# A change to a kernel

A Trainium2 kernel in raw Bass. Each change is traced through the code before it is run; then its result is given, and at the end why.

## The inputs

From the reference program:

~~~python
kernel_name = 'mk_gnn_preln_d1_gnn_r8_6d69e6'
~~~

The reference program's inputs, by name, type and shape:

~~~text
x: float32 [6250, 64]
src: int32 [200000]
dst: int32 [200000]
edge_attr_8: float32 [200000, 8]
L0_gnn_pp_W1: float32 [64, 64]
L0_gnn_pp_b1: float32 [64]
L0_gnn_pp_W2: float32 [64, 64]
L0_gnn_pp_b2: float32 [64]
L0_gnn_pi_W1: float32 [128, 64]
L0_gnn_pi_b1: float32 [64]
L0_gnn_pi_W2: float32 [64, 64]
L0_gnn_pi_b2: float32 [64]
L0_gnn_pi_W3: float32 [64, 512]
L0_gnn_ii_W1: float32 [64, 64]
L0_gnn_ii_b1: float32 [64]
L0_gnn_ii_W2: float32 [64, 64]
L0_gnn_ii_b2: float32 [64]
~~~

## The kernel

This version passes the check below. Parts that the changes do not touch are left out, as marked.

~~~python
from contextlib import ExitStack
import numpy as np
import concourse.bass as bass
from concourse import mybir
def program(nc, x, src, dst, edge_attr, pp_W1, pp_b1, pp_W2, pp_b2, pi_W1, pi_b1, pi_W2, pi_b2, pi_W3,
            ii_W1, ii_b1, ii_W2, ii_b2, out, u_tab, v_tab, loc_tab):
    f32, i32, u32, bf16 = mybir.dt.float32, mybir.dt.int32, mybir.dt.uint32, mybir.dt.bfloat16
    ALU, ACT, AX = mybir.AluOpType, mybir.ActivationFunctionType, mybir.AxisListType
    N, D = x.shape
    E, NB = edge_attr.shape
    P = 128
    EPS = 1e-5
    NPP = 50
    NP = N // NPP
    PAIRS = NPP // 2
    CHUNKS = [(q, min(4, PAIRS - q)) for q in range(0, PAIRS, 4)]
    NC = len(CHUNKS)
    HALF = 24
    X_CUTS = [0, 8, 24, 50]
    ON_ACT = (5, 6)
    SHARES = (slice(0, 112), slice(112, NP))
    TILES = 4
    GE = P * TILES
    FULL = E // GE
    PART = (E - FULL * GE) // TILES
    NG = FULL + 1
    RB = 4
    RQ = -(-NG // RB)
    W = P // 3
    BW = 512
    NBLK = -(-N // BW)
    F = NB * D
    FC = F // P
    NBT = TILES * NB
    QT = P // TILES
    UR = 8
    VR = 4
    HR = 4
    BR = 8
    BT = 4
    PIECE = 16
# ... lines 42 to 47 stand in the diff
    BATCHES = -(-EPP // SLICE)
# ... lines 49 to 56 stand in the diff
    with ctx:
        def sb(name, shape, dt=f32):
            return ctx.enter_context(nc.sbuf_tensor(name, shape, dt))
        def sem(name):
            return ctx.enter_context(nc.semaphore(name))
        def sems(name, n):
            return [sem(f"{name}{i}") for i in range(n)]
        x_sb = sb("x_sb", [NP, NPP * D])
        basis = sb("basis", [P, NG * NBT])
        src_e = sb("src_e", [P, NG * TILES], i32)
# ... lines 67 to 69 left out
        acc_all = sb("acc_all", [P, NBLK * BW])
        acc = acc_all[0:D + 1, :]
        ident = sb("ident", [P, P])
# ... lines 73 to 77 left out
        spread = sb("spread", [P, NB, D], bf16)
        g_sb = sb("g_sb", [P, FC, D])
        w_out = sb("w_out", [D + 1, D])
        z_bias = sb("z_bias", [P, 1])
# ... lines 82 to 87 stand in the diff
        hot = sb("hot", [P, HR, TILES, W])
        st_sb = sb("st_sb", [P, 2, GE])
        b_parts = sb("b_parts", [P, 2 * PIECE, TILES, QT], bf16)
        b_rest = sb("b_rest", [P, PIECE, TILES, NB])
        bt_sb = sb("bt_sb", [P, BR, P], bf16)
        o_sb = sb("o_sb", [P, 2, FC, GE])
# ... lines 94 to 102 left out
        w1 = sb("w1", [P, P])
        b1col = sb("b1col", [P, 1])
        p2 = sb("p2", [D, D])
        iw1 = sb("iw1", [D, D])
        wraw = sb("wraw", [D, 3, D])
        w3 = sb("w3", [D, D * NB])
# ... lines 109 to 111 left out
        b2col = sb("b2col", [D, 1])
        pb1col = sb("pb1col", [D, 1])
        b2row = sb("b2row", [1, D])
        uvw = sb("uvw", [P, 2, P])
        stats = sb("stats", [NP, 7, NPP])
        rowst = sb("rowst", [RQ, 5, RB])
        span1 = sb("span1", [1, 2])
        ones1 = sb("ones1", [1, P])
        zero1 = sb("zero1", [P, 1])
# ... lines 121 to 134 stand in the diff
        s_ps = [bank[4][:, 0:2 * P], bank[5][:, 0:2 * P]]
        z_ps, t_ps = bank[6][:, 0:2 * P], bank[6][:, 2 * P:2 * P + TILES * D]
        seg_ps = bank[7][0:D + 1, 0:W]
        y_area = bank[7][0:NP, D:D + SLICE * D]
        blk_ps = bank[7][0:D + 1, :]
        x_in = sems("x_in", len(X_CUTS) - 1)
        w1_in = sem("w1_in")
        w2_in = sem("w2_in")
        weights_in = sem("weights_in")
# ... lines 144 to 146 left out
        first = sem("first")
        var_made = sem("var_made")
        sq_done = sem("sq_done")
# ... lines 150 to 155 left out
        ht_ps_ready = sem("ht_ps_ready")
# ... lines 157 to 161 left out
        u_stored = sem("u_stored")
        v_ps_ready = sem("v_ps_ready")
        v_first = sem("v_first")
# ... lines 165 to 171 stand in the diff
        starts_ps = sem("starts_ps")
        flag_ready = sem("flag_ready")
# ... lines 174 to 176 left out
        held = sem("held")
        ld = sems("ld", LD)
# ... lines 179 to 184 stand in the diff
        part1r = sem("part1r")
        part2 = sem("part2_")
        part3 = sem("part3_")
        loc_ready = sem("loc_ready")
        hot_t_ready = sem("hot_t_ready")
        hot_ready = sem("hot_ready")
        s_ready = sem("s_ready")
        st_ready = sem("st_ready")
        turned = sem("turned")
        spread_ready = sem("spread_ready")
        o_ready = sem("o_ready")
# ... lines 196 to 221 left out
        def nodes_of(c):
            q0, n = CHUNKS[c]
# ... lines 224 to 230 stand in the diff
            return range(SLICE * b, min(SLICE * b + SLICE, EPP))
        def has(g):
            return 0 <= g < NG
        @block.sync
        def _(sp):
            xv = x.rearrange("(p i) d -> p (i d)", i=NPP)
            for k, (lo, hi) in enumerate(zip(X_CUTS, X_CUTS[1:])):
                for some in SHARES:
                    sp.dma_start(x_sb[some, lo * D:hi * D], xv[some, lo * D:hi * D]).then_inc(x_in[k], 16)
            edges = edge_attr[0:FULL * GE, :].rearrange("(g p j) b -> p g (j b)", p=P, j=TILES)
            bv = basis[:, :].rearrange("p (g f) -> p g f", f=NBT)
            ids = lambda of: of[0:FULL * GE].rearrange("(g p j) -> p g j", p=P, j=TILES)
            src_to = src_e[:, :].rearrange("p (g j) -> p g j", j=TILES)
            dst_to = dst_e.rearrange("p (g j) -> p g j", j=TILES)
            rest = lambda of: of[FULL * GE:E].rearrange("(p j) -> p j", j=TILES)
# ... lines 246 to 258 stand in the diff
                "(b q e) -> q b e", b=RB - 1, e=GE)).then_inc(rows_in, 16)
            sp.dma_start(dst_raw[0:FULL - whole, RB - 1, :], dst[whole * GE:FULL * GE].rearrange(
# ... lines 261 to 276 stand in the diff
            v_v = v_tab.rearrange("(p i) w d -> p i (w d)", i=NPP)
            for c in range(NC):
                i, n = nodes_of(c)
# ... lines 280 to 301 stand in the diff
                    for some in SHARES:
                        sp.dma_start(x_sb[some, lo * D:hi * D], of.rearrange("(p i) d -> p (i d)", i=hi - lo)[some, :]
# ... lines 304 to 306 left out
            def store_early(lo, hi):
                cols = slice(lo * D, hi * D)
# ... lines 309 to 319 stand in the diff
                            load_basis(k)
                        if g == (PIECES - 2) * PIECE:
                            load_last()
                        if g == PIECE // 2:
                            load_x()
                        if g == NG - 6:
                            sp.wait_ge(y_ready, 4)
                            store_early(0, 4 * SLICE)
# ... lines 328 to 340 stand in the diff
                    if k >= 2:
                        load_src(k)
                        load_basis(k)
                    sp.dma_start(dst_to[:, cut_of(k), :], ids(dst)[:, cut_of(k), :]).then_inc(cols_in, 16)
# ... lines 345 to 351 left out
            for b in range(2):
                cols = slice(b * LPP // 2 * D, (b + 1) * LPP // 2 * D)
                sp.wait_ge(y_ready, BATCHES + b + 1)
                for some in SHARES:
                    sp.dma_start(ol[some, cols], x_sb[some, EPP * D:][:, cols]).then_inc(stored, 16)
            sp.wait_ge(stored, 128)
        @block.gpsimd
        def _(pool):
            nc.gpsimd.memset(w1[:], 0.0)
            nc.gpsimd.memset(dst_raw[:, RB - 1, :], N)
            pool.drain().then_inc(padded, 1)
            nc.gpsimd.memset(ident[:], 0.0)
            pool.drain()
# ... lines 365 to 368 left out
            nc.gpsimd.memset(uvw[:], 0.0)
            nc.gpsimd.iota(iota_i[:, 0:1], pattern=[[0, 1]], base=0, channel_multiplier=1)
# ... lines 371 to 403 stand in the diff
                    pool.sem_inc(held, 1)
                    for j in range(TILES):
                        pool.indirect_dma_start(
                            out=u_rows[:, 0, j, :], out_offset=None, in_=u_tab[:, :],
                            in_offset=bass.IndirectOffsetOnAxis(ap=idx_u[:, j:j + 1].bitcast(u32), axis=0),
                        ).then_inc(g_rows, 16)
                        pool.indirect_dma_start(
                            out=v_rows[:, j, :, :].rearrange("p w d -> p (w d)"), out_offset=None, in_=v_lines,
                            in_offset=bass.IndirectOffsetOnAxis(ap=idx_v[:, j:j + 1].bitcast(u32), axis=0),
                        ).then_inc(g_rows, 16)
# ... lines 414 to 419 stand in the diff
            ]:
                act.dma_start(dest, source).then_inc(w2_in, 16)
            act.wait_ge(padded, 1)
            for dest, source in [(w1[0:D, 0:D], pp_W1), (w1[D:P, D:P], pp_W1), (b1col[:], twice(pp_b1))]:
                act.dma_start(dest, source).then_inc(w1_in, 16)
            x3 = x_sb[:, :].rearrange("p (i d) -> p i d", d=D)
            def root(h):
                i = (slice(0, HALF), slice(HALF, NPP))[h]
                act.wait_ge(var_made, h + 1)
                nc.scalar.activation(stats[:, 4, i], stats[:, 3, i], ACT.Sqrt).then_inc(sq_done, 1)
# ... lines 430 to 436 left out
            def relu(c):
                n = CHUNKS[c][1] * NP
                act.wait_ge(ht_ps_ready, c + 1)
                if c >= 2:
                    act.wait_ge(a_ps_ready, c - 1)
                nc.scalar.activation(h_t[:, c % 2, 0:n], bank[c % 2][:, 0:n], ACT.Relu).then_inc(ht_ready, 1)
            def tanh(c):
                q0, n = CHUNKS[c]
                act.wait_ge(a_ps_ready, c + 1)
                nc.scalar.activation(a_t[:, q0 * NP:(q0 + n) * NP], bank[2 + c % 2][:, 0:n * NP], ACT.Tanh,
                                     bias=b1col[:, 0:1]).then_inc(a_ready, 1)
# ... lines 448 to 450 left out
            nc.scalar.copy(wt[:].rearrange("p a d -> p (a d)"), bank[6][0:D, 0:3 * D]).then_inc(wprep_act, 1)
            root(0)
            act.wait_ge(wprep_pe, 2)
            nc.scalar.copy(a12[:].rearrange("p a d -> p (a d)"), bank[6][0:D, 0:2 * D]).then_inc(wprep_act, 1)
            act.wait_ge(wprep_pe, 3)
            nc.scalar.copy(uvw[0:D, 0, :], bank[6][0:D, 128:128 + P])
            nc.scalar.copy(uvw[D:P, 1, :], bank[6][D:P, 128:128 + P]).then_inc(wprep_act, 1)
# ... lines 458 to 468 left out
            for c in range(4, NC):
                relu(c)
                tanh(c - 1)
            tanh(NC - 1)
# ... lines 473 to 486 stand in the diff
                                            ACT.Identity, bias=rowst[:, 4, b:b + 1])
            act.wait_ge(rows_done, 1)
            for c in range(NC + 1):
                if c < NC:
# ... lines 491 to 495 left out
                if c == RB - 1:
                    act.drain().then_inc(loc_made, 1)
                if c == 1:
                    act.wait_ge(wprep_pe, 4)
                    nc.scalar.copy(s_bias[:], bank[6][:, 0:1])
                    nc.scalar.copy(w3t[:], bank[7][0:D, :]).then_inc(wprep_act, 1)
# ... lines 502 to 510 stand in the diff
            def tanh_z(r):
                return nc.scalar.activation(tt_sb[:, r, :], z_ps, ACT.Tanh, bias=z_bias[:, 0:1])
            def copy_t(r):
                return nc.scalar.copy(t_sb[:, r, :, 0:D].rearrange("p (h q) c -> p q h c", h=2),
                                      t_ps.rearrange("p (q h c) -> p q h c", q=2, h=2))
            def copy_st(r):
                tiles = st_sb[:, r, :].rearrange("p (a q j e) -> p j q a e", a=TILES, q=2, j=2)
                for j in range(2):
                    part = slice(j * D, (j + 1) * D)
                    for h in range(2):
                        last = nc.scalar.activation(tiles[h * D:(h + 1) * D, j], s_ps[r][part].rearrange(
                            "p (q a e) -> p q a e", q=2, a=TILES), ACT.Identity, bias=s_bias[part, 0:1])
# ... lines 523 to 533 stand in the diff
                        if g >= 2:
                            act.wait_ge(t_ps_ready, g - 1)
                        tanh_z(g % 2).then_inc(tt_ready, 1)
                        act.wait_ge(t_ps_ready, g + 1)
# ... lines 538 to 543 stand in the diff
                    copy_st(0)
                    act.drain().then_inc(g_st, 1)
# ... lines 546 to 550 left out
        def _(dve):
            x3 = x_sb[:, :].rearrange("p (i d) -> p i d", d=D)
            def bn_stats(i):
# ... lines 554 to 561 stand in the diff
                nc.vector.tensor_tensor(stats[:, 2, i], bn[:, i, 2], bn[:, i, 5], ALU.add)
                dve.drain()
                nc.vector.scalar_tensor_tensor(out=stats[:, 1, i], in0=stats[:, 1, i], scalar=0.25,
                                               in1=stats[:, 1, i], op0=ALU.mult, op1=ALU.mult)
                nc.vector.tensor_scalar(stats[:, 2, i], stats[:, 2, i], 1.0 / D, EPS, ALU.mult, ALU.add)
                dve.drain()
                nc.vector.tensor_tensor(stats[:, 3, i], stats[:, 2, i], stats[:, 1, i], ALU.add).then_inc(var_made, 1)
                nc.vector.tensor_scalar(stats[:, 0, i], stats[:, 0, i], 0.5, None, ALU.mult)
            def scale(h):
                i = (slice(0, HALF), slice(HALF, NPP))[h]
                dve.wait_ge(sq_done, h + 1)
                nc.vector.reciprocal(stats[:, 5, i], stats[:, 4, i])
                dve.drain()
                nc.vector.scalar_tensor_tensor(out=stats[:, 6, i], in0=stats[:, 0, i], scalar=-1.0,
                                               in1=stats[:, 5, i], op0=ALU.mult, op1=ALU.mult).then_inc(scales, 1)
            def norm(c):
                i, n = nodes_of(c)
                wide = [NP, n, D]
                nc.vector.tensor_tensor(xn[:, i, :], x3[:, i, :], stats[:, 0, i].unsqueeze(2).to_broadcast(wide),
                                        ALU.subtract)
                dve.drain()
                nc.vector.tensor_tensor(xn[:, i, :], xn[:, i, :], stats[:, 5, i].unsqueeze(2).to_broadcast(wide),
                                        ALU.mult).then_inc(normed_v, 1)
            def u_copy(c):
                i, n = nodes_of(c)
                dve.wait_ge(u_ps_ready, c + 1)
                nc.vector.tensor_copy(u_out[:, i, :], bank[4 + c % 2][0:NP, 0:n * D].rearrange(
                    "p (i d) -> p i d", d=D)).then_inc(u_ready, 1)
            dve.wait_ge(x_in[0], 32)
# ... lines 591 to 604 stand in the diff
            norm(4)
            dve.wait_ge(consts, 1)
            nc.vector.tensor_copy(ident_b[:], ident[:])
            nc.vector.tensor_copy(iota_p[:, 0:1], iota_i[:, 0:1])
            nc.vector.tensor_scalar(iota_i[:, 1:2], iota_i[:, 0:1], NB - 1, None, ALU.bitwise_and)
            dve.drain()
# ... lines 611 to 614 left out
            dve.drain()
# ... lines 616 to 619 left out
            dve.drain()
            nc.vector.tensor_scalar(rowst[:, 2, :], rowst[:, 0, :], float(N - W), None, ALU.min)
            u_copy(1)
            dve.drain()
# ... lines 624 to 626 left out
            dve.drain()
            nc.vector.tensor_reduce(
                out=rowst[FULL - (RB - 1) * RQ:FULL - (RB - 1) * RQ + 1, 1, RB - 1:RB],
                in_=dst_raw[FULL - (RB - 1) * RQ:FULL - (RB - 1) * RQ + 1, RB - 1, 0:E - FULL * GE],
                axis=AX.X, op=ALU.max)
            dve.drain()
# ... lines 633 to 645 left out
            dve.drain()
            nc.vector.tensor_scalar(span1[:, 1:2], span1[:, 1:2], float(EARLY), float(W), ALU.is_lt, ALU.mult)
            dve.drain()
            nc.vector.tensor_tensor(span1[:, 0:1], span1[:, 0:1], span1[:, 1:2], ALU.max)
            dve.drain()
            nc.vector.tensor_scalar(fast[:], span1[:, 0:1], float(W), None, ALU.is_lt).then_inc(flag_ready, 1)
            nc.vector.tensor_copy(base_row[:], bank[2][0:1, 0:NG]).then_inc(base_read, 1)
            dve.wait_ge(flag_ready, 1)
            is_fast = dve.value_load(fast[0:1, 0:1], min_val=0, max_val=1)
            def v_less(c):
                n = 2 * CHUNKS[c][1]
                dve.wait_ge(v_first, c + 1)
# ... lines 658 to 674 stand in the diff
                    st_sb[:, r, :].rearrange("p (j e) -> p j e", j=TILES).unsqueeze(2).to_broadcast(
                        [P, TILES, FC, P]),
                    spread_ps[:, :, :].rearrange("p j (c e) -> p j c e", c=FC), ALU.mult)
            def span_of(k):
                return min(PIECE, NG - k * PIECE)
# ... lines 680 to 686 left out
            def split_first(k):
                dve.wait_ge(ld[k % LD], ld_count(k))
                if k == PIECES - 1:
                    dve.wait_ge(last_in, 32)
                if k >= 2:
                    dve.wait_ge(turned, (k - 1) * (PIECE // BT))
                nc.vector.tensor_copy(parts_of(k)[:, :, :, 0:NB], basis_of(k)).then_inc(part1, 1)
# ... lines 694 to 697 left out
            def split_second(k):
                dve.wait_ge(part1r, k + 1)
                nc.vector.tensor_copy(parts_of(k)[:, :, :, NB:2 * NB], rest_of(k)).then_inc(part2, 1)
            def split_third(k):
                dve.wait_ge(part2, k + 1)
                nc.vector.tensor_tensor(parts_of(k)[:, :, :, 2 * NB:3 * NB], rest_of(k),
                                        parts_of(k)[:, :, :, NB:2 * NB], ALU.subtract).then_inc(part3, 1)
            def turn(m):
                g = m * BT
                dve.wait_ge(part3, g // PIECE + 1)
# ... lines 708 to 719 left out
            def pick_t(g):
                dve.wait_ge(loc_in[g % VR], 16 * (g // VR + 1))
                if g >= 2:
                    dve.wait_ge(s_ready, g - 1)
                nc.vector.tensor_scalar(hot_t[:, g % 2, :], loc_bc[0:3 * W, g % VR, :], iota_p[0:3 * W, 0:1], None,
                                        ALU.is_equal).then_inc(hot_t_ready, 1)
# ... lines 726 to 730 left out
            with dve.If(is_fast):
# ... lines 732 to 738 left out
                for n in STEPS:
# ... lines 740 to 779 left out
                    if has(n - 1):
                        g = n - 1
                        dve.wait_ge(st_ready, g + 1)
# ... lines 783 to 785 left out
                        products(g % 2).then_inc(o_ready, 1)
                dve.wait_ge(acc_done, NG)
                dve.drain().then_inc(acc_ready, 1)
            with dve.Else():
                for k in range(PIECES - LD, PIECES):
                    dve.wait_ge(ld[k % LD], ld_count(k))
                dve.wait_ge(last_in, 32)
                dve.wait_ge(cols_in, 16 * (PIECES + 1))
                dve.wait_ge(acc_zero, 1)
                dve.sem_inc(g_seg, 1)
                with dve.Fori(0, NG) as g:
# ... lines 797 to 806 left out
                    dve.drain()
                    nc.vector.tensor_scalar(idx_v[:], dcur[:], float(N - 1), None, ALU.min).then_inc(g_idx, 1)
                    nc.vector.tensor_tensor(left, values, parts[:, :, 0:NB], ALU.subtract)
                    dve.drain()
                    nc.vector.tensor_copy(parts[:, :, NB:2 * NB], left)
                    dve.drain()
                    nc.vector.tensor_tensor(parts[:, :, 2 * NB:3 * NB], left, parts[:, :, NB:2 * NB], ALU.subtract)
                    dve.drain()
# ... lines 815 to 817 left out
                    for w in (2, 1):
                        dve.drain()
# ... lines 820 to 825 left out
                    with dve.Fori(0, NBLK) as blk:
# ... lines 827 to 831 left out
                        dve.drain()
# ... lines 833 to 836 left out
                        dve.drain()
                dve.drain().then_inc(acc_ready, 1)
# ... lines 839 to 847 left out
        def _(pe):
            TWICE = (slice(0, D), slice(D, P))
            def transposes(c):
# ... lines 851 to 861 left out
                last.then_inc(ht_ps_ready, 1)
# ... lines 863 to 879 left out
            def u_rows_of(c):
# ... lines 881 to 885 left out
                layer2(c, 0, bank[4 + c % 2]).then_inc(u_ps_ready, 1)
            def v_rows_of(c):
# ... lines 888 to 894 stand in the diff
            last.then_inc(wprep_pe, 1)
            pe.wait_ge(wprep_act, 1)
            for k in range(2):
# ... lines 898 to 908 stand in the diff
            layer1(1)
            transposes(2)
            for c in range(3, NC + 2):
                if c < NC:
# ... lines 913 to 927 left out
            pe.wait_ge(weights_in, 16 * N_WEIGHTS)
# ... lines 929 to 949 left out
            pe.wait_ge(loc_made, 1)
            pe.wait_ge(wprep_act, 5)
            pe.wait_ge(u_ready, NC)
            for a in range(TILES):
                for b in range(RB):
                    n = min(RQ, NG - b * RQ)
                    last = nc.tensor.matmul(bank[4 + a][:, b * RQ:b * RQ + n], loc_rows[0:n, b, a, :],
                                            ident_b[0:n, 0:n], start=True, stop=True)
            last.then_inc(loc_ps, 1)
# ... lines 959 to 964 stand in the diff
                    return u >= lag
                return not last_pass or n + u - lag < NG
            def sum_v(u):
                for q in range(2):
                    for j in range(2):
                        tile = 2 * q + j
                        nc.tensor.matmul(
                            s_ps[u % 2][TWICE[j], q * P:(q + 1) * P].rearrange("k (a e) -> k a e", a=TILES),
                            v_win[:, u % VR, :],
                            hot_t[:, u % 2, :].rearrange("w (a t e) -> w t a e", a=TILES, t=TILES)[:, tile],
                            start=(q == 0), stop=False)
            def place_rows(rows, r, alone):
                for q in range(2):
                    last = nc.tensor.matmul(s_ps[r][:, q * P:(q + 1) * P],
                                            rows[:, 2 * q:2 * q + 2, :].rearrange("p j k -> p (j k)"), ident[:],
                                            start=alone and q == 0, stop=(q == 1))
                return last
# ... lines 982 to 1002 left out
            def y_slice(to, sums):
                for part in (slice(0, D), slice(D, NP)):
                    last = nc.tensor.matmul(to[part, :], sums[:, part], w_out[:], start=True, stop=True)
                return last
            def y_early(b, r):
                i = slices_of(b)
                for k in i[2 * r:2 * r + 2]:
# ... lines 1010 to 1028 stand in the diff
                    if of(2):
                        pe.wait_ge(o_ready, seen(2))
                    spread_basis((u - 1) % BR).then_inc(spread_ready, 1)
                if of(2):
                    pe.wait_ge(o_ready, seen(2))
                    if of(3):
                        pe.wait_ge(t_ready, seen(3))
                    z_group(u % 2).then_inc(z_ready, 1)
                if of(3):
                    pe.wait_ge(t_ready, seen(3))
                    pe.wait_ge(hot_ready, seen(3))
                    if of(4):
                        pe.wait_ge(acc_done, seen(4))
                    if last_pass:
                        b, r = divmod(n + u - Y_STEP, 4)
                        if r == 0 and 1 <= b <= BATCHES:
                            pe.wait_ge(y_ready, b)
                        if 0 <= b < BATCHES:
                            y_early(b, r)
                    for j in range(TILES):
                        last = nc.tensor.matmul(seg_ps, t_sb[:, (u - 3) % 2, j, :], hot[:, (u - 3) % HR, j, :],
                                                start=(j == 0), stop=(j == TILES - 1))
                    last.then_inc(seg_ready, 1)
# ... lines 1052 to 1062 stand in the diff
                    for u in range(UN):
                        step(n, u, False, True)
            with pe.Else():
                with pe.Fori(0, NG) as g:
                    pe.wait_ge(g_s, g + 1)
                    place_rows(s_sb, 0, True).then_inc(g_ps, 1)
# ... lines 1069 to 1096 left out
def kernel(**inputs):
# ... lines 1098 to 1106 left out
    u_tab = nc.dram_tensor("u_tab", (n_nodes, d), f32).ap()
    v_tab = nc.dram_tensor("v_tab", (n_nodes, 3, d), mybir.dt.bfloat16).ap()
    loc_tab = nc.dram_tensor("loc_tab", (392, 512), mybir.dt.bfloat16).ap()
# ... lines 1110 to 1112 left out
~~~

## The check

Each version is built for the chip and then run in the instruction-level simulator with its race detector on. The run must end, and the outputs must be finite and agree with the reference within bounds. A version can fail by a data race, a semaphore race, a deadlock, NaN or inf, wrong values, a read of memory that it has not written, or a refusal by the build. The simulator fills memory that was never written with NaN and refuses most reads of bytes that still belong to an earlier tile. The race detector takes semaphore waits and drains, with what follows from them, as order. Queue order serves between TensorE's matmuls and transposes, except in the row-tile case below; on another engine it does not order a compute instruction's write after an earlier compute instruction's read, whatever the distance. It also counts as data races, when nothing orders them, two engines on one PSUM bank and 32-partition quadrant, reads included; two matmuls from different row tiles of one tiling mode into one bank and quadrant; and two Pool instructions in which different Q7 cores both read or both write the same 16 partitions, the cores being counted from each operand's start partition. A wait on an engine's compute instruction covers its earlier compute instructions. Most reads of SBUF or PSUM bytes last written under another tensor's name are refused, padding included.

## Change 1, to the kernel above

~~~diff
--- before.py
+++ after.py
@@ -42,6 +42,10 @@
     PIECES = -(-FULL // PIECE)
     LD = 8
     UN = UR
+    RX = 6
+    UNIT = 2
+    UNITS = RX // UNIT
+    FIRST = 2 * UN
     EARLY = N // 5 * 4
     EPP, LPP = EARLY // NP, (N - EARLY) // NP
     SLICE = 7
@@ -49,8 +53,8 @@
     LATE_G = NG - 33
     Y_STEP = LATE_G + 6
     LOOP_END = Y_STEP // UN * UN
-    VPR = 4
     assert EPP * NP == EARLY and LPP * NP == N - EARLY and LPP == 10 and Y_STEP + 4 * BATCHES < NG + 4
+    assert UNIT * TILES * D == 512 and UNITS * UNIT == RX < UN and FIRST <= PIECE and FIRST % UN == 0
     assert NP * NPP == N and PART * TILES + FULL * GE == E and F == FC * P and NG <= PIECE * PIECES
     assert 3 * NB <= QT == 32 and UN % BR == 0 and 2 * D == P and RQ <= P
     ctx = ExitStack()
@@ -82,6 +86,8 @@
         s_bias = sb("s_bias", [P, 1])
         fast = sb("fast", [1, 1], i32)
         u_rows = sb("u_rows", [P, UR, TILES, D])
+        u_first = sb("u_first", [P, FIRST, TILES, D])
+        xstats = sb("xstats", [P, 7, RX * TILES])
         v_win = sb("v_win", [3 * W, VR, D], bf16)
         loc_bc = sb("loc_bc", [P, VR, GE], bf16)
         hot_t = sb("hot_t", [3 * W, 2, GE], bf16)
@@ -121,14 +127,21 @@
         dst_raw = sb("dst_raw", [RQ, RB, GE], i32)
         loc_rows = sb("loc_rows", [RQ, RB, TILES, P], bf16)
         a_t = acc_all[:, 0:PAIRS * NP]
-        v_parts = acc_all[0:NP, PAIRS * NP:PAIRS * NP + VPR * 12 * D].bitcast(bf16).rearrange(
-            "p (r i w d) -> p r i w d", r=VPR, w=3, d=D)
+        def v_part(c):
+            start = PAIRS * NP + 12 * D * c if c < 4 else 12 * D * (c - 4)
+            return acc_all[0:NP, start:start + 3 * D * CHUNKS[c][1]].bitcast(bf16).rearrange(
+                "p (i w d) -> p i w d", w=3, d=D)
         h_t = st_sb[:, :, 0:4 * NP]
         u_out = basis[0:NP, 8 * PIECE * NBT:8 * PIECE * NBT + NPP * D].rearrange("p (i d) -> p i d", d=D)
         v_rest = loc_bc[0:NP].rearrange("p r e -> p (r e)").bitcast(f32).rearrange("p (r i d) -> p r i d", r=2, d=D)
         node_area = o_sb[0:NP, :, :, :].rearrange("p a c e -> p (a c e)")
         xn = node_area[:, 0:NPP * D].rearrange("p (i d) -> p i d", d=D)
         bn = node_area[:, NPP * D:NPP * (D + 6)].rearrange("p (i s) -> p i s", s=6)
+        x_rows = u_first[:, 0:RX, :, :].rearrange("p g j d -> p (g j) d")
+        edge_area = o_sb[:, :, :, :].rearrange("p a c e -> p (a c e)")
+        xn_e = edge_area[:, 0:RX * TILES * D].rearrange("p (i d) -> p i d", d=D)
+        a_e = edge_area[:, RX * TILES * D:RX * TILES * D + 1024].rearrange("p (r e) -> p r e", r=2)
+        bn_e = edge_area[:, 4096 - RX * TILES * 6:4096].rearrange("p (i s) -> p i s", s=6)
         spread_ps = ctx.enter_context(nc.psum_tensor("spread_ps", [P, TILES, FC * P], f32))
         bank = [spread_ps[:, i, :] for i in range(TILES)] + [
             ctx.enter_context(nc.psum_tensor(f"bank{i}", [P, 512], f32))[:, :] for i in range(TILES, 8)]
@@ -165,7 +178,7 @@
         v_rested = sem("v_rested")
         v_second = sem("v_second")
         v_ready = sem("v_ready")
-        v_stored = sems("v_stored", VPR)
+        v_stored = sem("v_stored")
         rows_done = sem("rows_done")
         loc_made = sem("loc_made")
         loc_stored = sem("loc_stored")
@@ -179,6 +192,16 @@
         last_in = sem("last_in")
         cols_in = sem("cols_in")
         u_in = sems("u_in", UR)
+        u_first_in = sems("u_first_in", FIRST - RX)
+        src_first = sem("src_first")
+        x_rows_in = sems("x_rows_in", UNITS)
+        e_normed = sem("e_normed")
+        e_ht_ps = sem("e_ht_ps")
+        e_ht = sem("e_ht")
+        e_a_ps = sem("e_a_ps")
+        e_a = sem("e_a")
+        e_u_ps = sem("e_u_ps")
+        e_u = sem("e_u")
         v_in = sems("v_in", VR)
         loc_in = sems("loc_in", VR)
         part1 = sem("part1_")
@@ -224,7 +247,6 @@
             return slice(2 * q0, 2 * (q0 + n)), 2 * n
         def ld_count(k):
             return 32 * (k // LD + 1)
-        V_STORES = [32 * len(range(i, NC, VPR)) for i in range(VPR)]
         N_WEIGHTS = 8
         STEPS = range(NG + 5)
         def slices_of(b):
@@ -246,13 +268,22 @@
             def cut_of(k):
                 return slice(k * PIECE, min((k + 1) * PIECE, FULL))
             def load_src(k):
-                sp.dma_start(src_to[:, cut_of(k), :], ids(src)[:, cut_of(k), :]).then_inc(ld[k % LD], 16)
+                some = slice(max(RX, cut_of(k).start), cut_of(k).stop)
+                sp.dma_start(src_to[:, some, :], ids(src)[:, some, :]).then_inc(ld[k % LD], 16)
             def load_basis(k):
                 sp.dma_start(bv[:, cut_of(k), :], edges[:, cut_of(k), :]).then_inc(ld[k % LD], 16)
             def load_last():
                 sp.dma_start(src_e[0:PART, FULL * TILES:], rest(src)).then_inc(last_in, 16)
                 sp.dma_start(basis[0:PART, FULL * NBT:], edge_attr[FULL * GE:E, :].rearrange(
                     "(p j) b -> p (j b)", j=TILES)).then_inc(last_in, 16)
+            col = lambda v: v.rearrange("(p a) -> p a", a=1)
+            row = lambda v: v.rearrange("(a d) -> a d", a=1)
+            twice = lambda v: v.rearrange("(a p c) -> a p c", a=1, c=1).to_broadcast([2, D, 1])
+            for dest, source in [
+                (b2col[:], col(pp_b2)), (pb1col[:], col(pi_b1)), (b2row[:], row(pi_b2)), (w3[:], pi_W3),
+                (iw1[:], ii_W1), (w_out[0:D, :], ii_W2), (w_out[D:D + 1, :], row(ii_b2)), (z_bias[:], twice(ii_b1)),
+            ]:
+                sp.dma_start(dest, source).then_inc(weights_in, 16)
             sp.wait_ge(padded, 1)
             whole = (RB - 1) * RQ
             sp.dma_start(dst_raw[:, 0:RB - 1, :], dst[0:whole * GE].rearrange(
@@ -261,16 +292,8 @@
                 "(q e) -> q e", e=GE)).then_inc(rows_in, 16)
             sp.dma_start(dst_raw[FULL - whole:FULL - whole + 1, RB - 1, 0:E - FULL * GE],
                          dst[FULL * GE:E].rearrange("(q e) -> q e", q=1)).then_inc(rows_in, 16)
+            load_basis(0)
             load_src(0)
-            col = lambda v: v.rearrange("(p a) -> p a", a=1)
-            row = lambda v: v.rearrange("(a d) -> a d", a=1)
-            twice = lambda v: v.rearrange("(a p c) -> a p c", a=1, c=1).to_broadcast([2, D, 1])
-            for dest, source in [
-                (b2col[:], col(pp_b2)), (pb1col[:], col(pi_b1)), (b2row[:], row(pi_b2)), (w3[:], pi_W3),
-                (iw1[:], ii_W1), (w_out[0:D, :], ii_W2), (w_out[D:D + 1, :], row(ii_b2)), (z_bias[:], twice(ii_b1)),
-            ]:
-                sp.dma_start(dest, source).then_inc(weights_in, 16)
-            load_basis(0)
             load_src(1)
             load_basis(1)
             u_v = u_tab.rearrange("(p i) d -> p i d", i=NPP)
@@ -280,22 +303,24 @@
                 sp.wait_ge(u_ready, c + 1)
                 for some in SHARES:
                     sp.dma_start(u_v[some, i, :], u_out[some, i, :]).then_inc(u_stored, 16)
-            sp.wait_ge(loc_made, 1)
-            sp.dma_start(loc_tab.rearrange("(b q) e -> q b e", b=RB),
-                         loc_rows[:, :, :, :].rearrange("q b j p -> q b (j p)")).then_inc(loc_stored, 16)
-            for c in range(NC):
-                i, n = nodes_of(c)
-                sp.wait_ge(v_ready, c + 1)
-                for some in SHARES:
-                    sp.dma_start(v_v[some, i, :], v_parts[some, c % VPR, 0:n, :, :].rearrange("p i w d -> p i (w d)")
-                                 ).then_inc(v_stored[c % VPR], 16)
+            def store_v():
+                for c in range(NC):
+                    i, n = nodes_of(c)
+                    if c == 3:
+                        sp.wait_ge(loc_made, 1)
+                        sp.dma_start(loc_tab.rearrange("(b q) e -> q b e", b=RB),
+                                     loc_rows[:, :, :, :].rearrange("q b j p -> q b (j p)")).then_inc(loc_stored, 16)
+                    sp.wait_ge(v_ready, c + 1)
+                    for some in SHARES:
+                        sp.dma_start(v_v[some, i, :], v_part(c)[some].rearrange("p i w d -> p i (w d)")
+                                     ).then_inc(v_stored, 16)
+                sp.wait_ge(loc_stored, 16)
+            def load_loc(g):
+                sp.dma_start(loc_bc[0:3 * W, g % VR, :], loc_tab[g:g + 1, :].to_broadcast([3 * W, GE])
+                             ).then_inc(loc_in[g % VR], 16)
             sp.wait_ge(base_read, 1)
             sp.wait_ge(flag_ready, 1)
             is_fast = sp.value_load(fast[0:1, 0:1], min_val=0, max_val=1)
-            for i in range(VPR):
-                sp.wait_ge(v_stored[i], V_STORES[i])
-            sp.wait_ge(loc_stored, 16)
-            sp.wait_ge(u_stored, 32 * NC)
             def load_x():
                 sides = [(0, EPP, x[0:EARLY, :]), (EPP, NPP, x[EARLY:N, :])]
                 for lo, hi, of in sides:
@@ -309,11 +334,16 @@
                 for some in SHARES:
                     sp.dma_start(oe[some, cols], x_sb[some, cols]).then_inc(stored, 16)
             with sp.If(is_fast):
+                store_v()
+                for g in range(VR):
+                    load_loc(g)
+                sp.wait_ge(v_stored, 32 * NC)
+                sp.wait_ge(u_stored, 32 * NC)
                 for n in range(NG):
                     if has(n):
                         g = n
                         k = g // PIECE + 2
-                        if g % PIECE == 0 and k < PIECES:
+                        if g % PIECE == 2 and k < PIECES:
                             if k >= LD:
                                 sp.wait_ge(part1, k - LD + 1)
                             load_src(k)
@@ -328,13 +358,14 @@
                         start = sp.value_load(base_row[0:1, g:g + 1], min_val=0, max_val=N - W)
                         if g >= VR:
                             sp.wait_ge(hot_t_ready, g - VR + 1)
-                        sp.dma_start(loc_bc[0:3 * W, g % VR, :], loc_tab[g:g + 1, :].to_broadcast(
-                            [3 * W, GE])).then_inc(loc_in[g % VR], 16)
-                        if g >= VR:
+                            load_loc(g)
                             sp.wait_ge(s_ready, g - VR + 1)
                         sp.dma_start(v_win[:, g % VR, :], v_tab[bass.ds(start, W), :, :].rearrange("n w d -> w n d")
                                      ).then_inc(v_in[g % VR], 16)
             with sp.Else():
+                store_v()
+                sp.wait_ge(v_stored, 32 * NC)
+                sp.wait_ge(u_stored, 32 * NC)
                 for k in range(PIECES):
                     if k >= LD:
                         sp.wait_ge(ld[k % LD], ld_count(k - LD))
@@ -371,33 +402,42 @@
             pool.drain().then_inc(consts, 1)
             nc.gpsimd.iota(iota_f[:], pattern=[[1, BW]], base=0, channel_multiplier=0,
                            allow_small_or_imprecise_dtypes=True)
-            nc.gpsimd.memset(b_parts[:], 0.0)
+            nc.gpsimd.memset(b_parts[:, :, :, 3 * NB:QT], 0.0)
             nc.gpsimd.memset(t_sb[:], 1.0)
             nc.gpsimd.memset(basis[:, FULL * NBT:], 0.0)
             nc.gpsimd.memset(src_e[:, FULL * TILES:], 0)
             nc.gpsimd.memset(dst_e[:, FULL * TILES:], N)
             pool.drain().then_inc(consts, 1)
+            def gather(out, table, g, j):
+                return pool.indirect_dma_start(
+                    out=out[:, j, :], out_offset=None, in_=table[:, :],
+                    in_offset=bass.IndirectOffsetOnAxis(
+                        ap=src_e[:, g * TILES + j:g * TILES + j + 1].bitcast(u32), axis=0))
+            pool.wait_ge(src_first, 16)
+            for g in range(RX):
+                for j in range(TILES):
+                    gather(u_first[:, g, :, :], x, g, j).then_inc(x_rows_in[g // UNIT], 16)
             pool.wait_ge(flag_ready, 1)
             is_fast = pool.value_load(fast[0:1, 0:1], min_val=0, max_val=1)
-            pool.wait_ge(u_stored, 32 * NC)
             with pool.If(is_fast):
-                for g in range(NG):
+                pool.wait_ge(u_stored, 32 * NC)
+                pool.wait_ge(ld[0], ld_count(0))
+                for g in range(RX, FIRST):
+                    for j in range(TILES):
+                        gather(u_first[:, g, :, :], u_tab, g, j).then_inc(u_first_in[g - RX], 16)
+                for g in range(FIRST, NG):
                     k = g // PIECE
                     if g == FULL:
                         pool.wait_ge(last_in, 32)
                     if g % PIECE == 0:
                         pool.wait_ge(ld[k % LD], ld_count(k))
-                    if g >= UR:
+                    if g >= FIRST + UR:
                         pool.wait_ge(s_ready, g - UR + 1)
                     for j in range(TILES):
-                        pool.indirect_dma_start(
-                            out=u_rows[:, g % UR, j, :], out_offset=None, in_=u_tab[:, :],
-                            in_offset=bass.IndirectOffsetOnAxis(
-                                ap=src_e[:, g * TILES + j:g * TILES + j + 1].bitcast(u32), axis=0),
-                        ).then_inc(u_in[g % UR], 16)
+                        gather(u_rows[:, g % UR, :, :], u_tab, g, j).then_inc(u_in[g % UR], 16)
             with pool.Else():
-                for i in range(VPR):
-                    pool.wait_ge(v_stored[i], V_STORES[i])
+                pool.wait_ge(u_stored, 32 * NC)
+                pool.wait_ge(v_stored, 32 * NC)
                 v_lines = v_tab.rearrange("n w d -> n (w d)")
                 with pool.Fori(0, NG) as g:
                     pool.wait_ge(g_idx, g + 1)
@@ -414,6 +454,8 @@
         @block.scalar
         def _(act):
             twice = lambda v: v.rearrange("(a p c) -> a p c", a=1, c=1).to_broadcast([2, D, 1])
+            act.dma_start(src_e[:, 0:RX * TILES].rearrange("p (g j) -> p g j", j=TILES),
+                          src[0:RX * GE].rearrange("(g p j) -> p g j", p=P, j=TILES)).then_inc(src_first, 16)
             for dest, source in [
                 (wraw[:, 0, :], pp_W2), (wraw[:, 1:3, :], pi_W1.rearrange("(h k) d -> k h d", h=2)),
                 (p2[:], pi_W2),
@@ -473,14 +515,12 @@
             def v_one(c):
                 n = 2 * CHUNKS[c][1]
                 act.wait_ge(v_ps_ready, c + 1)
-                if c >= VPR:
-                    act.wait_ge(v_stored[c % VPR], 32 * (c // VPR))
-                nc.scalar.copy(v_parts[:, c % VPR, 0:n, 0, :],
+                nc.scalar.copy(v_part(c)[:, :, 0, :],
                                bank[c % 4][0:NP, 0:n * D].rearrange("p (i d) -> p i d", d=D)).then_inc(v_first, 1)
             def v_two(c):
                 n = 2 * CHUNKS[c][1]
                 act.wait_ge(v_rested, c + 1)
-                nc.scalar.copy(v_parts[:, c % VPR, 0:n, 1, :], v_rest[:, c % 2, 0:n, :]).then_inc(v_second, 1)
+                nc.scalar.copy(v_part(c)[:, :, 1, :], v_rest[:, c % 2, 0:n, :]).then_inc(v_second, 1)
             def places(b):
                 return nc.scalar.activation(loc_rows[:, b, :, :].rearrange("q a (j e) -> q a j e", j=TILES),
                                             dst_raw[:, b, :].rearrange("q (a e j) -> q a j e", a=TILES, j=TILES),
@@ -502,9 +542,26 @@
                 if c == RB:
                     act.wait_ge(wprep_pe, 5)
                     nc.scalar.copy(g_sb[:].rearrange("p c d -> p (c d)"), bank[7][:, 0:FC * D]).then_inc(wprep_act, 1)
+            act.wait_ge(var_made, 3)
+            nc.scalar.activation(xstats[:, 4, :], xstats[:, 3, :], ACT.Sqrt).then_inc(sq_done, 1)
+            def relu_e(i):
+                act.wait_ge(e_ht_ps, i + 1)
+                if i >= 2:
+                    act.wait_ge(e_a_ps, i - 1)
+                nc.scalar.activation(st_sb[:, i % 2, :], bank[i % 2 * 2], ACT.Relu).then_inc(e_ht, 1)
+            def tanh_e(i):
+                act.wait_ge(e_a_ps, i + 1)
+                if i >= 2:
+                    act.wait_ge(e_u_ps, i - 1)
+                nc.scalar.activation(a_e[:, i % 2, :], bank[i % 2 * 2 + 1], ACT.Tanh, bias=b1col[:, 0:1]
+                                     ).then_inc(e_a, 1)
+            for i in range(UNITS + 1):
+                if i < UNITS:
+                    relu_e(i)
+                if i >= 1:
+                    tanh_e(i - 1)
             act.wait_ge(v_ready, NC)
-            for i in range(VPR):
-                act.wait_ge(v_stored[i], V_STORES[i])
+            act.wait_ge(v_stored, 32 * NC)
             nc.scalar.copy(acc, zero1[0:D + 1, 0:1].to_broadcast([D + 1, NBLK * BW])).then_inc(acc_zero, 1)
             act.wait_ge(flag_ready, 1)
             is_fast = act.value_load(fast[0:1, 0:1], min_val=0, max_val=1)
@@ -523,11 +580,6 @@
                 return last
             with act.If(is_fast):
                 for n in STEPS:
-                    if has(n):
-                        act.wait_ge(s_ready, n + 1)
-                        if has(n - 2):
-                            act.wait_ge(o_ready, n - 1)
-                        copy_st(n % 2).then_inc(st_ready, 1)
                     if has(n - 2):
                         g = n - 2
                         act.wait_ge(z_ready, g + 1)
@@ -538,6 +590,11 @@
                         if g >= 2:
                             act.wait_ge(seg_ready, g - 1)
                         copy_t(g % 2).then_inc(t_ready, 1)
+                    if has(n):
+                        act.wait_ge(s_ready, n + 1)
+                        if has(n - 2):
+                            act.wait_ge(o_ready, n - 1)
+                        copy_st(n % 2).then_inc(st_ready, 1)
             with act.Else():
                 with act.Fori(0, NG) as g:
                     act.wait_ge(g_ps, g + 1)
@@ -554,8 +611,11 @@
                 for k in i:
                     last = nc.vector.bn_stats(bn[:, k, :], x3[:, k, :])
                 return last
-            def variance(h):
-                i = (slice(0, HALF), slice(HALF, NPP))[h]
+            def bn_stats_e(i):
+                dve.wait_ge(x_rows_in[i], 16 * UNIT * TILES)
+                for k in range(i * UNIT * TILES, (i + 1) * UNIT * TILES):
+                    nc.vector.bn_stats(bn_e[:, k, :], x_rows[:, k, :])
+            def variance(bn, stats, i):
                 dve.drain()
                 nc.vector.tensor_tensor(stats[:, 0, i], bn[:, i, 1], bn[:, i, 4], ALU.add)
                 nc.vector.tensor_tensor(stats[:, 1, i], bn[:, i, 1], bn[:, i, 4], ALU.subtract)
@@ -591,14 +651,14 @@
             bn_stats(range(0, 8))
             dve.wait_ge(x_in[1], 32)
             bn_stats(range(8, 24))
-            variance(0)
+            variance(bn, stats, slice(0, HALF))
             dve.wait_ge(x_in[2], 32)
             bn_stats(range(24, 32))
             scale(0)
             norm(0)
             norm(1)
             bn_stats(range(32, 50))
-            variance(1)
+            variance(bn, stats, slice(HALF, NPP))
             norm(2)
             scale(1)
             norm(3)
@@ -658,17 +718,43 @@
                 if c >= 2:
                     dve.wait_ge(v_ready, c - 1)
                 nc.vector.tensor_tensor(v_rest[:, c % 2, 0:n, :], bank[c % 4][0:NP, 0:n * D].rearrange(
-                    "p (i d) -> p i d", d=D), v_parts[:, c % VPR, 0:n, 0, :], ALU.subtract).then_inc(v_rested, 1)
+                    "p (i d) -> p i d", d=D), v_part(c)[:, :, 0, :], ALU.subtract).then_inc(v_rested, 1)
             def v_three(c):
                 n = 2 * CHUNKS[c][1]
                 dve.wait_ge(v_second, c + 1)
-                nc.vector.tensor_tensor(v_parts[:, c % VPR, 0:n, 2, :], v_rest[:, c % 2, 0:n, :],
-                                        v_parts[:, c % VPR, 0:n, 1, :], ALU.subtract).then_inc(v_ready, 1)
+                nc.vector.tensor_tensor(v_part(c)[:, :, 2, :], v_rest[:, c % 2, 0:n, :], v_part(c)[:, :, 1, :],
+                                        ALU.subtract).then_inc(v_ready, 1)
+            def norm_e(i):
+                rows = slice(i * UNIT * TILES, (i + 1) * UNIT * TILES)
+                wide = [P, UNIT * TILES, D]
+                nc.vector.tensor_tensor(xn_e[:, rows, :], x_rows[:, rows, :],
+                                        xstats[:, 0, rows].unsqueeze(2).to_broadcast(wide), ALU.subtract)
+                dve.drain()
+                nc.vector.tensor_tensor(xn_e[:, rows, :], xn_e[:, rows, :],
+                                        xstats[:, 5, rows].unsqueeze(2).to_broadcast(wide), ALU.mult
+                                        ).then_inc(e_normed, 1)
+            def copy_e(i):
+                dve.wait_ge(e_u_ps, i + 1)
+                nc.vector.tensor_copy(u_first[:, i * UNIT:(i + 1) * UNIT, :, :].rearrange("p g j d -> p (g j d)"),
+                                      bank[i % 2 * 2]).then_inc(e_u, 1)
             for c in range(NC + 1):
                 if c < NC:
                     v_less(c)
                 if c >= 1:
                     v_three(c - 1)
+                if c in (2, 3, 4):
+                    bn_stats_e(c - 2)
+                if c == 5:
+                    variance(bn_e, xstats, slice(0, RX * TILES))
+            dve.wait_ge(sq_done, 3)
+            nc.vector.reciprocal(xstats[:, 5, :], xstats[:, 4, :])
+            dve.drain()
+            dve.wait_ge(ht_ps_ready, NC)
+            norm_e(0)
+            norm_e(1)
+            norm_e(2)
+            for i in range(UNITS):
+                copy_e(i)
             def products(r):
                 return nc.vector.tensor_tensor(
                     o_sb[:, r, :, :].rearrange("p c (j e) -> p j c e", j=TILES),
@@ -888,7 +974,11 @@
                 if c >= 4:
                     pe.wait_ge(v_rested, c - 3)
                 layer2(c, 1, bank[c % 4]).then_inc(v_ps_ready, 1)
+            def warm(n):
+                for _ in range(n):
+                    nc.tensor.matmul(bank[7][:, 0:P], ident[:], ident[:], start=True, stop=True)
             pe.wait_ge(consts, 1)
+            warm(10)
             pe.wait_ge(w2_in, 48)
             for k in range(3):
                 last = nc.tensor.transpose(bank[6][0:D, k * D:(k + 1) * D], wraw[:, k, :], ident[0:D, 0:D])
@@ -898,11 +988,13 @@
                 last = nc.tensor.matmul(bank[6][0:D, k * D:(k + 1) * D], wt[:, 1 + k, :], p2[:], start=True,
                                         stop=True)
             last.then_inc(wprep_pe, 1)
+            warm(3)
             pe.wait_ge(wprep_act, 2)
             for half in TWICE:
                 last = nc.tensor.matmul(bank[6][half, 128:128 + P], wt[:, 0, :],
                                         a12[:].rearrange("p a d -> p (a d)"), start=True, stop=True)
             last.then_inc(wprep_pe, 1)
+            warm(4)
             transposes(0)
             layer1(0)
             transposes(1)
@@ -959,6 +1051,36 @@
             pe.wait_ge(made, 1)
             pe.wait_ge(wprep_act, 5)
             pe.wait_ge(v_rested, NC)
+            def transposes_e(i):
+                pe.wait_ge(e_normed, i + 1)
+                if i >= 2:
+                    pe.wait_ge(e_u, i - 1)
+                for q in range(TILES):
+                    k = i * UNIT * TILES + 2 * q
+                    last = nc.tensor.transpose(bank[i % 2 * 2][:, q * P:(q + 1) * P],
+                                               xn_e[:, k:k + 2, :].rearrange("p i d -> p (i d)"), ident[:])
+                last.then_inc(e_ht_ps, 1)
+            def layer1_e(i):
+                pe.wait_ge(e_ht, i + 1)
+                if i >= 2:
+                    pe.wait_ge(e_a, i - 1)
+                nc.tensor.matmul(bank[i % 2 * 2 + 1], w1[:], st_sb[:, i % 2, :], start=True, stop=True
+                                 ).then_inc(e_a_ps, 1)
+            def layer2_e(i):
+                pe.wait_ge(e_a, i + 1)
+                for q in range(TILES):
+                    last = nc.tensor.matmul(bank[i % 2 * 2][:, q * P:(q + 1) * P].rearrange("p (i d) -> p i d", d=D),
+                                            a_e[:, i % 2, q * P:(q + 1) * P], uvw[:, :, 0:D], start=True, stop=True)
+                last.then_inc(e_u_ps, 1)
+            transposes_e(0)
+            transposes_e(1)
+            layer1_e(0)
+            layer1_e(1)
+            layer2_e(0)
+            transposes_e(2)
+            layer2_e(1)
+            layer1_e(2)
+            layer2_e(2)
             is_fast = pe.value_load(fast[0:1, 0:1], min_val=0, max_val=1)
             def has_group(n, u, lag, first, last_pass):
                 if first:
@@ -1010,19 +1132,11 @@
                     last = y_slice(y_area[:, (k - i.start) * D:(k - i.start + 1) * D], early[:, k, :])
                     if k == i.stop - 1:
                         last.then_inc(y_ps, 1)
-            def step(n, u, first, last_pass):
+            def step(n, u, first, last_pass, own=False):
                 def of(lag):
                     return has_group(n, u, lag, first, last_pass)
                 def seen(lag, more=0):
                     return n + (u - lag + 1 + more)
-                if of(0):
-                    pe.wait_ge(v_in[u % VR], n * (16 // VR) + 16 * (u // VR + 1))
-                    pe.wait_ge(hot_t_ready, seen(0))
-                    if of(2):
-                        pe.wait_ge(st_ready, seen(2))
-                    sum_v(u)
-                    pe.wait_ge(u_in[u], n * (64 // UR) + 64)
-                    place_rows(u_rows[:, u, :, :], u % 2, False).then_inc(s_ready, 1)
                 if of(1):
                     if (u - 1) % BT == 0:
                         pe.wait_ge(turned, (n >> 2) + ((u - 1) // BT + 1))
@@ -1052,11 +1166,28 @@
                 if of(2):
                     pe.wait_ge(tt_ready, seen(2))
                     t_transposes(u % 2).then_inc(t_ps_ready, 1)
+                if of(0):
+                    pe.wait_ge(v_in[u % VR], n * (16 // VR) + 16 * (u // VR + 1))
+                    pe.wait_ge(hot_t_ready, seen(0))
+                    if of(2):
+                        pe.wait_ge(st_ready, seen(2))
+                    sum_v(u)
+                    if own:
+                        if n + u < RX:
+                            pe.wait_ge(e_u, (n + u) // UNIT + 1)
+                        else:
+                            pe.wait_ge(u_first_in[n + u - RX], 16 * TILES)
+                        rows = u_first[:, n + u, :, :]
+                    else:
+                        pe.wait_ge(u_in[u], n * (64 // UR) - (FIRST // UR - 1) * 64)
+                        rows = u_rows[:, u, :, :]
+                    place_rows(rows, u % 2, False).then_inc(s_ready, 1)
             with pe.If(is_fast):
                 pe.wait_ge(loc_ready, 1)
-                for u in range(UN):
-                    step(0, u, True, False)
-                with pe.Fori(UN, LOOP_END, UN) as n:
+                for n in range(0, FIRST, UN):
+                    for u in range(UN):
+                        step(n, u, n == 0, False, own=True)
+                with pe.Fori(FIRST, LOOP_END, UN) as n:
                     for u in range(UN):
                         step(n, u, False, False)
                 for n in range(LOOP_END, NG + 5, UN):
~~~

### Trace

1. Diff, in order.
   - Constants RX=6, UNIT=2, UNITS=3, FIRST=16; VPR is gone.
   - New SBUF `u_first`, `xstats`; `v_part(c)` replaces the ring; views `x_rows`, `xn_e`, `a_e`, `bn_e` lie over `u_first` and `o_sb`.
   - `v_stored` becomes one semaphore; `u_first_in`, `src_first`, `x_rows_in` and the `e_*` semaphores are new.
   - SP: `load_src` skips groups 0..5, weights move earlier, `store_v` and `load_loc` appear, pieces load at `g % PIECE == 2`.
   - Pool: `b_parts` memset shrinks; x rows are gathered for 6 groups; 6..15 go to `u_first`, later ones to `u_rows`.
   - ACT: `src_first` DMA, third Sqrt, `relu_e`/`tanh_e`, `copy_st` last in a step.
   - DVE: `bn_stats_e`, third variance, `norm_e`, `copy_e`.
   - : `warm`, the three `_e` layers in banks 0..3, the `of(0)` part moved to the end of `step`, two Python passes.

2. Sizes. `loc_tab` has 392 rows, so RQ=98. With NP=125 (consistent with SHARES, LPP==10 and the 6656 columns), N=6250, NBLK=13, seven chunks. FC=4 gives `o_sb` 4096 floats. `u_first` adds 16384 B and `xstats` 672 B. The full SBUF total cannot be formed, as tensor lines are left out; the printed ones come to roughly 197 kB against about 208 KiB usable.

3. `v_part`. c=0..3 start at 3125+768c and end at 6197 < 6656. c=4,5,6 occupy 0..768, 768..1536, 1536..1728, over `a_t` chunks 0..3 (columns 0..2000). Does PE still read them? `v_one(4)` waits `v_ps_ready` 5, so PE is past `v_rows_of(4)`, and chunks 0..3 were read earlier. U reads: `v_rows_of(4)` waits `v_rested` 1, which DVE raises after its U copies. Chunks 4..6 sit at 2000..3125, untouched. Each part is unique, so dropping the ring wait leaves no reuse. `acc` is zeroed after `act.wait_ge(v_stored, 32 * NC)` = 224, all 14 DMAs.

4. `v_rest` lives in `loc_bc`. `load_loc(0)` comes after `store_v`, which has waited `v_ready` 7; that covers `v_three` and, through `v_second`, `v_two`. `loc_stored` is waited at the end of `store_v`. Moving the flag waits ahead of the stores makes no cycle visible: DVE raises `base_read` before `v_less` and needs no V store.

5. `src_e` columns 0..23 come from ACT's DMA, 24.. from SP. Pool waits `src_first` 16, then gathers; `x_rows_in[i]` reaches 2*4*16=128, which equals `16 * UNIT * TILES`. The Else path reads columns 0..23 on DVE without `src_first`; DVE has passed `x_rows_in`, which follows Pool's wait, so it is ordered. `ld_count(0)` = 32 is source plus basis.

6. Overlays in `o_sb`: `xn_e` 0..1536, `a_e` 1536..2560, `bn_e` 3952..4096; node `xn` 0..3200, `bn` 3200..3500. `bn_e` touches neither during the V loop. `norm_e(0)` writes over `xn` after `dve.wait_ge(ht_ps_ready, NC)`, so PE's transposes have read it. `products(0)` overwrites `xn_e` and `a_e` behind `spread_ready`, which PE raises after `layer2_e(2)`.

7. Statistics. `variance` opens with a drain over `bn_stats_e`. The halving of `xstats[:, 0]` follows `var_made`, so `sq_done` 3 does not cover it; does `norm_e` read it early? `dve.drain()` after the reciprocal does cover it. The Trainium skill warns that a same-engine read-after-write needs such an order. `sq_done` counts 1, 2, 3 in ACT's order.

8. Edge pipeline by hand. PE: T0 to bank 0, T1 to bank 2, L1(0) to bank 1, L1(1) to bank 3, L2(0) to bank 0, T2 to bank 0 after `e_u` 1. ACT: relu 0, relu 1, tanh 0, relu 2, tanh 1, tanh 2. T2 needs `e_normed` 3 and `copy_e(0)`; DVE finishes all norms first, then copies on `e_u_ps` 1. Relu 2 needs T2, which needs only tanh 0. L2(1) comes after T2 and needs tanh 1. No cycle. L2(0) overwrites bank 0 after `e_ht` 1, so relu 0 has read it. L1(2) waits `e_a` 1 for bank 1; relu 2 waits `e_a_ps` 1; tanh 2 waits `e_u_ps` 1 for its `a_e` half.

9. Are banks 0..3 free at T0? `v_rested` 7 covers DVE, and DVE's `v_less` waited ACT's `v_first`. PE also waits `made`; its increment is in left-out lines, so its place is not judged.

10. Values. Each transpose takes two rows, giving `(i d)` on 128 partitions; `w1` is block diagonal; `uvw[:, :, 0:D]` puts U for row i in columns i*64. Four 128-column outputs fill 512 = (g j d) of one unit. This matches the `copy_e` target. Four `start=True` matmuls share a bank, but none accumulates, so cleared bits cost nothing.

11. `copy_e(i)` overwrites `x_rows` read by `norm_e(i)`. `e_u_ps` i+1 follows `e_normed` i+1, which closes this read-then-write on DVE. Pool writes only groups 6..15 beside it.

12. Is spread over banks 0..3 at u=1 too early? Only `e_u` 1 has been waited by then, while `copy_e(2)` reads bank 0. However `turned` 1 is also waited, and DVE's turns come after all three copies; that wait covers them.

13. Counts in `step`. `u_in[u]` at n=16 is 128-64=64, at n=24 it is 128: correct. Pool at g=24 waits `s_ready` 17, freeing slot 0. Group 8's `v_in[0]` wait is 32+16=48, its third load. `u_first_in` needs 64.

14. New order in `step` m. PE does spread m-1, z m-2, seg m-3, T m-2, then S m. Spread needs `o_ready` m-1, from DVE step m-1, whose `st_ready` m-1 needs S of m-2, issued in PE step m-2. ACT first takes z and t of m-2, then S of m, the same order as PE. `seg_ready` g-1 = m-3 exists by then. `acc_done` m-3 relates to group m-4; the DVE lines are left out, yet `pick_t` up to two ahead would still find its S issued. Bank 6 stays guarded by `tt_ready` and `t_ready`, banks 4/5 by `st_ready` m-1.

15. Memset of `b_parts` now covers 24..31 only. The last turn takes groups 388..391 while NG is about 391; that extra slot was filled by the piece two earlier, so it is not raw. Loading piece k=8 at g=98 comes after `u_stored`, so `u_out` inside `basis` is safe.

16. `warm` uses `ident` after `consts` 1 and writes bank 7, whose first shown reader is much later, behind `wprep_pe` 4. PE order serves among full-array matmuls.

17. Weighing. No printed line leads to a failure. The riskiest new access is spread over banks 0..3 beside `copy_e(2)`, closed by `pe.wait_ge(turned, ...)`. The residue is the unseen place of `made` and the SBUF total. A pass is expected.

Verdict before the run: it passes the check (chance of passing: 82 in 100).

### Result

The version passed the check.

## Why change 1 passed

A near version deadlocked:

~~~text
DeadlockException: Deadlock detected!
simulate(): machine quiescent with 11 timeline(s) still parked — deadlock:
  Core 0: PE waits for ACT, ACT waits for PE.
  The program has branches, so an instruction said to be still to come may never run.
  Core 0: PE is stuck at I-28079 (Matmult, kernel.py:1121): tt_ready (Sem200) is 0 and must be >= 1. ACT I-12297 (Activation, kernel.py:569) would add 1, but comes 5 instructions after I-12291, where ACT is stuck; 390 more instructions would add to it.
[cut]
~~~

From that version to this one:

~~~diff
--- before.py
+++ after.py
@@ -581,9 +581,4 @@
             with act.If(is_fast):
                 for n in STEPS:
-                    if has(n):
-                        act.wait_ge(s_ready, n + 1)
-                        if has(n - 2):
-                            act.wait_ge(o_ready, n - 1)
-                        copy_st(n % 2).then_inc(st_ready, 1)
                     if has(n - 2):
                         g = n - 2
@@ -596,4 +591,9 @@
                             act.wait_ge(seg_ready, g - 1)
                         copy_t(g % 2).then_inc(t_ready, 1)
+                    if has(n):
+                        act.wait_ge(s_ready, n + 1)
+                        if has(n - 2):
+                            act.wait_ge(o_ready, n - 1)
+                        copy_st(n % 2).then_inc(st_ready, 1)
             with act.Else():
                 with act.Fori(0, NG) as g:
~~~

The place where this could most easily break is step 2 of the new PE order. PE runs `z_group`, then `pe.wait_ge(tt_ready, seen(2))` and `t_transposes`, and only then `place_rows(...).then_inc(s_ready, 1)`. At step 2, `seen(2)` is 1, and the third `s_ready` increment stands behind that wait.

ACT fits this because `tanh_z(g % 2).then_inc(tt_ready, 1)` for g = 0 now comes before `act.wait_ge(s_ready, n + 1)`, which asks for 3. It needs only `z_ready` 1, which PE has already issued. `copy_t` then takes `t_ps_ready` 1, and `copy_st` comes last.

The near version kept `copy_st` first. The message shows PE at a Matmult with `tt_ready` 0 where 1 is needed, and ACT stopped 5 instructions before the Activation that would add it. ACT's own wait is cut from the message; it is likely `s_ready` 3. The 1 + 390 increments match 391 groups, so this is the first one.

In the kernel before the change, `copy_st` stood first on ACT, but PE also issued group n's sums before the z and transpose work.

The deciding rule comes from the code and the message: at least one of the two in-order queues must reach the increment the other awaits before its own blocking wait.

On a chip. No chip run of this version is shown, and a pass in the simulator leaves that open.

The trace in hindsight. Step 14 decided it: "ACT first takes z and t of m-2, then S of m, the same order as PE". Step 17 nevertheless called the spread beside `copy_e(2)` the riskiest access.

Step 2 is false in "roughly 197 kB": with its own sizes, the printed tensors come to about 185 kB per partition.

Step 6 is false in "`products(0)` overwrites `xn_e` and `a_e`": it covers columns 0..2048, while `a_e` runs 1536..2560, so `products(1)` takes the rest.

Step 8 is false in "which needs only tanh 0": T2 also stands behind `layer1_e(1)`, hence relu 1, and waits for `e_normed` 3 and `e_u` 1. No cycle follows.

Steps 2 (total), 3 (U copies), 5 (Else reads), 9 (`made`), 12 (`turned`) and 14 (DVE order) rest partly on left-out lines; N in step 2 is inferred. The pass settles the space doubt for the build and the `made` doubt for the checker.

To carry over. When one engine's work is reordered inside a software-pipelined step, run the first step where two lags are live on both queues, and check that at least one of the two engines reaches the increment the other awaits before its own blocking wait.
